# A change to a kernel

A Trainium2 kernel in raw Bass. Each change is traced through the code before it is run; then its result is given, and at the end why.

## The inputs

From the reference program:

~~~python
kernel_name = 'mk_cond_seq_d1_seqx_r4_96e6b1'
~~~

The reference program's inputs, by name, type and shape:

~~~text
x: float32 [8, 512, 256]
cond_1024: float32 [8, 256]
L0_cond_Wc: float32 [256, 1536]
L0_cond_bc: float32 [1536]
L0_cond_Wq: float32 [256, 256]
L0_cond_bq: float32 [256]
L0_cond_Wk: float32 [256, 256]
L0_cond_bk: float32 [256]
L0_cond_Wv: float32 [256, 256]
L0_cond_bv: float32 [256]
L0_cond_Wo: float32 [256, 256]
L0_cond_bo: float32 [256]
L0_cond_W1: float32 [256, 1024]
L0_cond_b1: float32 [1024]
L0_cond_W2: float32 [1024, 256]
L0_cond_b2: float32 [256]
~~~

## The kernel

This version passes the check below. Parts that the changes do not touch are left out, as marked.

~~~python
from contextlib import ExitStack
import concourse.bass as bass
from concourse import mybir
F32 = mybir.dt.float32
F32R = mybir.dt.float32r
BF16 = mybir.dt.bfloat16
ALU = mybir.AluOpType
ACT = mybir.ActivationFunctionType
AXX = mybir.AxisListType.X
NB, S, H = 8, 512, 256
NH, DH = 16, 16
MLP = 4 * H
P = 128
KC = H // P
TT = S // P
JT = MLP // P
NSLOT = 6
STACKED = 2 * NSLOT * 16
PART_SLOTS = (((0, 3, 5), (1, 4), (2,)), ((2, 4, 5), (1, 3), (0,)))
MROW = NSLOT * DH
KROWS = MROW + 2
G = 4
NG = NH // G
STEPS = NG * TT
EPS = 1e-5
ORDER = (0, 2, 1, 3)
QK_BANKS = (4, 5, 2, 3)
DOWN_BANK = 2
MOD_BANKS = (1, 6, 7)
# ... lines 30 to 36 stand in the diff
NEW_BLOCKS = (0,) * 6 + (4,) * (STEPS - 6)
OLD_TURN = 5
def max_banks(*stretches):
    used, bank_of, back = {}, [], []
    for n, banks in enumerate(banks for banks, blocks in stretches for _ in range(blocks)):
        bank = min(banks, key=lambda b: used.get(b, -1))
        bank_of.append(bank)
        back.append(n - used[bank] if bank in used else 0)
        used[bank] = n
    return tuple(bank_of), tuple(back)
def attention(blocks):
    for s, n in enumerate(blocks):
        alone = n if s < 2 or s % TT == 1 else min(n, 2) if s % TT == 2 else 0
# ... lines 50 to 58 stand in the diff
def dit_block(nc, x, c, Wc, bc, Wq, bq, Wk, bk, Wv, bv, Wo, bo, W1, b1, W2, b2, out,
              c6_scr, y_scr, r_scr):
    with ExitStack() as ctx:
        def sb(name, shape, dt=F32):
            return ctx.enter_context(nc.sbuf_tensor(name, shape, dt))
        def sem(name):
            return ctx.enter_context(nc.semaphore(name))
        ps = ctx.enter_context(nc.psum_tensor("ps", [P, 8, 512], F32))
        wqkvo = [sb(f"wqkvo_{n}", [P, 4, KC, H], F32R) for n in ("hi", "lo")]
        w1 = [sb(f"w1_{n}", [P, KC, MLP], F32R) for n in ("hi", "lo")]
        w2 = [sb(f"w2_{n}", [P, JT, H], F32R) for n in ("hi", "lo")]
# ... lines 70 to 72 left out
        bqk = bias_t[:, 0:2 * KC].rearrange("p (n c) -> p n c", n=2)
        bv_t = bias_t[:, 2 * KC:3 * KC]
        b1_t = bias_t[:, 3 * KC:]
        ident = sb("ident", [P, P])
        mhalf = sb("mhalf", [P, TT])
        warm = sb("warm", [P, 2])
        mod = sb("mod", [P, 12, NB])
# ... lines 80 to 88 left out
        zl = [sb(f"zl{n}", [P, KC, S], F32R) for n in (1, 2)]
        qst = [sb(f"qst{n}", [P, NH, S], BF16) for n in (0, 1)]
# ... lines 91 to 96 stand in the diff
        mrow = sb("mrow", [NH, 2, S], BF16)
        prob = sb("prob", [P, 2, G, S])
        prob_flat = prob[:].rearrange("p n g s -> p (n g s)")
        parts = prob_flat[:, 0:6 * S].bitcast(BF16).rearrange("p (j n s) -> p j n s", j=4, n=3)
        rest = prob_flat[:, 6 * S:8 * S].rearrange("p (n s) -> p n s", n=2)
# ... lines 102 to 113 left out
        hh = sb("hh", [P, HR, S], F32R)
        hl = sb("hl", [P, HR, S], F32R)
# ... lines 116 to 125 stand in the diff
        xa_loaded, xb_loaded = sem("xa_loaded"), sem("xb_loaded")
        xd_loaded = sem("xd_loaded")
# ... lines 128 to 131 left out
        xn_done = [sem(f"xn_done{n}") for n in (1, 2)]
        tp_done = [sem(f"tp_done{n}") for n in (1, 2)]
        z_done = [sem(f"z_done{n}") for n in (1, 2)]
        zh_done = [sem(f"zh_done{n}") for n in (1, 2)]
# ... lines 136 to 142 stand in the diff
        v_done = sem("v_done")
        vaug_done = sem("vaug_done")
# ... lines 145 to 181 left out
        def runs(i, lag):
            return not isinstance(i, int) or 0 <= i + lag < NB
        def later(i, lag, n):
            return not isinstance(i, int) or i + lag >= n
        def final(b):
            return isinstance(b, int) and b == NB - 1
        def z_of(n, b):
            return rb if n == 1 and final(b) else z[n]
        def zh_of(n, b):
            return zh[0] if final(b) else zh[n]
# ... lines 192 to 197 left out
        def x1_of(b):
            return xa if final(b) else x1
        def at(b, n):
            return isinstance(b, int) and b == n
# ... lines 202 to 217 stand in the diff
        @block.sync
        def _(sp):
            sp.dma_start(stage[0:NB, 1, 0:H], c).then_inc(c_loaded, 16)
            sp.dma_start(xa[:], x[0].rearrange("(t p) f -> p t f", p=P)).then_inc(xa_loaded, 16)
            for k in range(KC):
                sp.dma_start(wc_half[k][:, 0:2 * H], Wc[k * P:(k + 1) * P, 0:2 * H]).then_inc(wc_loaded[0], 16)
# ... lines 224 to 235 left out
            for k in range(KC):
                sp.dma_start(wc_half[k][:, 2 * H:], Wc[k * P:(k + 1) * P, 2 * H:]).then_inc(wc_loaded[1], 16)
# ... lines 238 to 248 stand in the diff
            def step(i, par):
                if runs(i, 2) and not early(i):
                    b = i + 2
                    sp.wait_ge(tp_done[0], b)
                    sp.dma_start(xa[:], x[bass.ds(b, 1)].rearrange("o (t p) f -> p (o t) f", p=P)).then_inc(xa_loaded, 16)
                if runs(i, 0):
                    if later(i, 0, 1):
                        sp.wait_ge(x1_done, i)
                    sp.dma_start(xd[:], x[bass.ds(i, 1)].rearrange("o (t p) f -> p (o t) f", p=P)).then_inc(xd_loaded, 16)
                    sp.dma_start(ga[:], c6_scr[bass.ds(i, 1), G1 * H:(G1 + 1) * H].broadcast_to([P, H])).then_inc(ga_loaded, 16)
                if runs(i, -1):
                    if later(i, -1, 1):
                        sp.wait_ge(o_gated, i - 1)
                    sp.dma_start(gm[:], c6_scr[bass.ds(i - 1, 1), G2 * H:(G2 + 1) * H].broadcast_to([P, H])).then_inc(gm_loaded, 16)
                def load_maxima(stack, first, last, loaded):
                    for n in range(2):
                        sp.dma_start(stack[MROW + n:MROW + n + 1, first:last, :], mrow[0:last - first, n, :]).then_inc(loaded, 16)
# ... lines 266 to 268 left out
                if runs(i, 0):
# ... lines 270 to 273 left out
                        sp.wait_ge(y_written[n], 32 * i + 32)
                    sp.dma_start(den, y_scr[:, DH, :].rearrange("h (a s) -> h a s", s=NH * S // P)).then_inc(den_loaded, 16)
# ... lines 276 to 287 stand in the diff
                    sp.wait_ge(c6_written, 16)
                    sp.wait_ge(mod_turned, 2)
                    sp.wait_ge(bias_turned, 1)
                    sp.wait_ge(w_split, 2)
                    sp.wait_ge(vo_split, 2)
# ... lines 293 to 310 stand in the diff
                    sp.wait_ge(half_rows, 2)
                    load_maxima(qst[1 - par], 0, NH // 2, half_loaded)
                elif runs(i, 1):
                    sp.wait_ge(mrow_done, 2 * i + 4)
                    load_maxima(qst[1 - par], 0, NH, m_loaded)
                if runs(i, -1):
                    sp.wait_ge(o_done, i)
                    sp.dma_start(out[bass.ds(i - 1, 1)].rearrange("o (t p) f -> p (o t) f", p=P), osb[:]).then_inc(out_written, 16)
            schedule(step, sp)
            sp.wait_ge(out_written, 16 * NB)
        @block.gpsimd
        def _(pool):
            pool.memset(ident[:], 0.0).then_inc(ident_set, 1)
            pool.wait_ge(ident_set, 1)
            pool.affine_select(out=ident[:], in_=ident[:], compare_op=ALU.not_equal, fill=1.0, base=0,
                               pattern=[[-1, P]], channel_multiplier=1).then_inc(ident_set, 1)
# ... lines 327 to 340 stand in the diff
                pool.tensor_tensor(wqkvo[1][:, w].rearrange("p n c f -> p (n c f)"), stage[:, 0, 1024:2048],
                                   wqkvo[0][:, w].rearrange("p n c f -> p (n c f)").bitcast(F32), ALU.subtract).then_inc(vo_split, 1)
            def norm(n, b):
                pool.wait_ge(stat_done[n], 3 * b + 3)
# ... lines 345 to 350 stand in the diff
                    norm(1, i - 1)
                if runs(i, 2) and later(i, 2, 2):
                    norm(0, i + 2)
                if early(i) and not later(i, 2, 1):
                    norm(0, 0)
                    value_weights()
# ... lines 357 to 362 stand in the diff
                    pool.wait_ge(gb2_done, i)
                    pool.wait_ge(xn_done[1], i)
                    pool.tensor_tensor(x1_of(i - 1)[:], x1_of(i - 1)[:], gbias.unsqueeze(1).broadcast_to([P, TT, H]),
                                       ALU.add).then_inc(x1g_done, 1)
                if runs(i, -1) and not final(i - 1):
# ... lines 368 to 393 stand in the diff
                        pool.wait_ge(hh_done, JT * b + j + 1)
                        pool.tensor_tensor(hl[:, j % HR, :], hb[:, j % HB, :], hh[:, j % HR, :].bitcast(F32), ALU.subtract).then_inc(hl_done, 1)
                        if final(i) and j == LN2_AT:
# ... lines 397 to 401 left out
        def _(act):
            act.wait_ge(warm_set, 1)
            act.wait_ge(c_turned, 1)
            act.activation(z[0][:, 0, 0:KC * NB], ps[:, 0, 0:KC * NB], ACT.Exp, scale=-1.0).then_inc(c_exp, 1)
            act.wait_ge(const_set, 1)
            act.activation(kst[0][MROW:KROWS, :, :], mhalf[MROW:KROWS, 0:1].unsqueeze(2).broadcast_to([KROWS - MROW, NH, S]), ACT.Copy,
                           scale=2.0).then_inc(krows_set, 1)
            def load_table(func):
                act.activation(warm[:, 1:2], warm[:, 0:1], func)
            def modulate(n, b, banks, shift, scale):
                act.wait_ge(tp_done[n], b + 1)
                if n == 1 and later(b, 3, 3) and (not isinstance(b, int) or b + 3 < NB):
                    act.wait_ge(zl_done[0], b + 4)
                if n == 0 and later(b, -4, 0):
                    act.wait_ge(hl_done, JT * (b - 3))
                if n == 1 and final(b):
                    act.wait_ge(yn_done, NB)
                elif n == 1 and later(b, -1, 0):
# ... lines 420 to 428 stand in the diff
                    act.wait_ge(y_written[g % 2], 32 * b + 16)
                elif later(b, 0, 1):
                    act.wait_ge(yn_done, b)
                act.activation(ysb[:, g % 2, :], ps[:, 4 + g % 2, :], ACT.Copy).then_inc(y_evac, 1)
            def step(i, par):
                if runs(i, 0):
                    for m in range(KC):
                        act.wait_ge(stack_loaded[m], STACKED * (i + 2) if runs(i, 1) else STACKED * NB)
                    for s in range(STEPS):
                        for p in range(2):
# ... lines 439 to 443 left out
                            act.activation(prob[:, s % 2, 2 * p:2 * p + 2, :], ps[:, 2 * p:2 * p + 2, :], ACT.Exp,
                                           scale=1.0 / DH).then_inc(exp_done, 1)
# ... lines 446 to 451 left out
                if early(i) and not later(i, 2, 1):
                    act.wait_ge(wqkvo_loaded[1], 32)
                    act.activation(wqkvo[0][:, 2:4].rearrange("p n c f -> p (n c f)"), stage[:, 0, 1024:2048], ACT.Copy).then_inc(vo_split, 1)
# ... lines 455 to 458 left out
                if runs(i, 2):
                    b = i + 2
                    for n, j in enumerate(ORDER):
# ... lines 462 to 464 left out
                        if later(i, 2, 1) and not runs(i, 0):
# ... lines 466 to 479 stand in the diff
                        load_table(ACT.Gelu)
                    for j in range(JT):
# ... lines 482 to 484 left out
                        else:
                            act.wait_ge(zl_done[1], i)
                        act.activation(hb[:, j % HB, :], ps[:, 4 + j % 2, :], ACT.Gelu, bias=b1_t[:, j:j + 1]).then_inc(gelu_done, 1)
# ... lines 488 to 493 left out
        def _(pe):
            def three(out_, ah, al, bh, bl, start, stop=True):
# ... lines 496 to 501 stand in the diff
                m = pe.transpose(ps[:, 0, k * NB:(k + 1) * NB], stage[0:NB, 1, k * P:(k + 1) * P], ident[0:NB, 0:NB])
# ... lines 503 to 510 left out
            def turn_modulation(turn, first, last):
                pe.wait_ge(c6_added, turn)
# ... lines 513 to 524 stand in the diff
                    for t in range(TT):
                        m = pe.transpose(ps[:, bank + k, t * P:(t + 1) * P], xn_of(n, b)[:, t, k * P:(k + 1) * P], ident[:])
                m.then_inc(tp_done[n], 1)
            block_at = [0]
# ... lines 529 to 533 left out
            def whole(out, weights, moving):
                return pe.matmul(out, weights, moving, start=True, stop=True)
            spare_used = {}
# ... lines 537 to 543 stand in the diff
                    block_at[0] = (n + 1) % (NH * TT)
                    h, t = n // TT, n % TT
                    if back[n]:
                        pe.wait_ge(max_done, 64 * (i + 1) + n - back[n] + 1)
                    if t == 0 and h % 8 == 0:
                        pe.wait_ge(stack_loaded[h // 8], STACKED * (i + 2))
                    if n == 0:
                        if later(i, 1, 1):
                            pe.wait_ge(mrow_done, 2 * (i + 1))
# ... lines 553 to 558 stand in the diff
                    if bank == 4:
# ... lines 560 to 581 left out
            def first_transposed(b, par, p):
                if p == 0:
                    if later(b, 0, 1):
# ... lines 585 to 590 stand in the diff
                transposed_scores(b, par, 0, p)
            def step(i, par):
                has_b, has_c, has_a, has_mlp = runs(i, 1), runs(i, 0), runs(i, 2), runs(i, -1)
# ... lines 594 to 600 stand in the diff
                    pe.wait_ge(vaug_done, 2 * (i + 2) if has_b else 2 * NB)
                    for s in range(STEPS):
                        old, new = c_blocks(i, s)
# ... lines 604 to 618 left out
                        if s > TT and s % TT == 2 and has_b:
                            pe.wait_ge(y_evac, NG * i + s // TT)
                        between(2, old + new)
# ... lines 622 to 630 stand in the diff
                if early(i) and has_b:
                    pe.wait_ge(mod_set, 3)
                scores(i, par, turn_blocks(i)[0])
                if has_mlp and not final(i - 1):
                    transposes(1, i - 1, 0)
                scores(i, par, turn_blocks(i)[1])
# ... lines 637 to 642 stand in the diff
                            if m == 0 and has_c:
                                pe.wait_ge(y_evac, NG * (i + 1) + w - 1)
                                spare_free(4 + w)
                            for k in range(KC):
                                if m == 0 and w == 0:
                                    pe.wait_ge(zh_done[0], 2 * b + k + 1)
# ... lines 649 to 651 left out
                        pe.wait_ge(zl_done[0], b + 1)
# ... lines 653 to 660 left out
                        pe.wait_ge(vo_split, 2)
# ... lines 662 to 667 stand in the diff
                                      wqkvo[0][:, 2, k, :], wqkvo[1][:, 2, k, :], k == 0 and t % 2 == 0)
                        if t % 2:
                            m.then_inc(v_done, 1)
                        scores(i, par, v_blocks(i)[t])
                    if not later(i, 2, 1):
                        turn_modulation(2, 4, 12)
# ... lines 674 to 679 stand in the diff
                            first_transposed(i + 1, 1 - par, 0)
                        f = slice(t * P, (t + 1) * P)
                        for k in range(KC):
# ... lines 683 to 691 stand in the diff
                        f = slice(t * P, (t + 1) * P)
                        for k in range(KC):
                            m = pe.matmul(ps[:, bank + t // 2, (t % 2) * H:(t % 2 + 1) * H], yl[:, k, f], wqkvo[0][:, 3, k, :],
# ... lines 695 to 697 left out
                if has_mlp:
                    b = i - 1
                    def up(j):
                        if j >= 2:
                            pe.wait_ge(gelu_done, JT * b + j - 1)
                        else:
                            if j == 0:
                                pe.wait_ge(zh_done[1], 2 * i)
# ... lines 706 to 716 left out
                        if j == 0:
                            pe.wait_ge(zl_done[1], i)
                        for k in range(KC):
                            m = pe.matmul(ps[:, 4 + j % 2, :], w1[0][:, k, f], zl_of(1, b)[:, k, :], start=False, stop=k == KC - 1)
                        m.then_inc(w1_done, 1)
                    def down(j):
# ... lines 723 to 728 stand in the diff
                            f = slice(t * P, (t + 1) * P)
                            m = three(ps[:, DOWN_BANK + t // 2, (t % 2) * H:(t % 2 + 1) * H], hh[:, j % HR, f], hl[:, j % HR, f],
                                      w2[0][:, j, :], w2[1][:, j, :], j == 0 and t % 2 == 0, j == JT - 1)
# ... lines 732 to 735 left out
                    for j in range(JT):
# ... lines 737 to 742 left out
                        if final(i) and j == WO_AT:
                            wo_products(6)
                        if final(i) and j == TURN_AT:
# ... lines 746 to 757 stand in the diff
                    elif has_a:
# ... lines 759 to 762 left out
        def _(dve):
# ... lines 764 to 767 left out
            dve.reciprocal(z[0][:, 0, 64:64 + KC * NB], e).then_inc(silu_done, 1)
            dve.wait_ge(silu_done, 2)
            dve.tensor_tensor(yc[:, 1, 0:KC * NB], ps[:, 0, 0:KC * NB], z[0][:, 0, 64:64 + KC * NB], ALU.mult).then_inc(silu_done, 1)
            def statistics(n, b, src, t):
                if t == 0:
                    if later(b, 0, 1):
                        dve.wait_ge(xn_done[n], b)
# ... lines 775 to 778 left out
                    else:
                        dve.wait_ge(xa_loaded, 16 if at(b, 0) else 16 * b)
# ... lines 781 to 813 left out
            def set_modulation(turn, first, last, scale):
                dve.wait_ge(mod_turned, turn)
                dve.tensor_copy(mod[:, first:last, :].rearrange("p n b -> p (n b)"), ps[:, 0, 64 + first * NB:64 + last * NB]).then_inc(mod_set, 1)
                dve.wait_ge(mod_set, 2 * turn - 1)
                dve.tensor_scalar(mod[:, 2 * scale:2 * scale + 2, :], mod[:, 2 * scale:2 * scale + 2, :], 1.0, None, ALU.add).then_inc(mod_set, 1)
            def query_weights():
                w = slice(0, 2)
                src = stage[:, 0, 0:1024]
                dve.wait_ge(wqkvo_loaded[0], 32)
                dve.tensor_copy(wqkvo[0][:, w].rearrange("p n c f -> p (n c f)"), src).then_inc(w_split, 1)
                dve.wait_ge(w_split, 1)
                dve.tensor_tensor(wqkvo[1][:, w].rearrange("p n c f -> p (n c f)"), src,
                                  wqkvo[0][:, w].rearrange("p n c f -> p (n c f)").bitcast(F32), ALU.subtract).then_inc(w_split, 1)
# ... lines 827 to 835 left out
            dve.tensor_copy(bias_t[:], ps[:, 1, 0:3 * KC + JT]).then_inc(bias_set, 1)
            dve.wait_ge(bias_set, 1)
            block_at = [0]
            def row_max(i, blocks):
                if not runs(i, 1):
                    return
                banks, _ = max_of(i + 1)
                for _ in range(blocks):
                    n = block_at[0]
                    block_at[0] = (n + 1) % (NH * TT)
                    if n == 0 and later(i, 1, 1):
                        dve.wait_ge(mt_done, i + 1)
# ... lines 848 to 859 stand in the diff
                    return
                if turned is mt_done:
# ... lines 862 to 868 left out
                dve.tensor_copy(mrow[0:heads, 0, :], ps[0:heads, bank, :]).then_inc(done, 1)
                dve.wait_ge(done, 2 * (i + 1) + 1)
                dve.tensor_tensor(mrow[0:heads, 1, :], ps[0:heads, bank, :], mrow[0:heads, 0, :], ALU.subtract).then_inc(done, 1)
            def step(i, par):
                has_b, has_c, has_a, has_mlp = runs(i, 1), runs(i, 0), runs(i, 2), runs(i, -1)
# ... lines 874 to 876 left out
                for s in range(STEPS):
                    old, new = c_blocks(i, s)
                    for n in range(max(4, old)):
# ... lines 880 to 883 left out
                        if n < 2:
# ... lines 885 to 887 left out
                            if has_a and later(i, 2, 2):
                                for k in ln1.get(s, ())[n:n + 1]:
# ... lines 890 to 916 stand in the diff
                for n in range(4):
                    if n == 3:
# ... lines 919 to 925 stand in the diff
                        row_max(i, qk_blocks(i)[n])
                row_max(i, sum(v_blocks(i)[2:4]))
                if has_a and not later(i, 2, 1):
# ... lines 929 to 932 left out
                def y_norm(part):
# ... lines 934 to 937 left out
                    if part == 1:
                        dve.wait_ge(v_done, 2 * (i + 3) if has_a else 2 * NB)
# ... lines 940 to 949 left out
                def residual(wo_out):
# ... lines 951 to 954 left out
                    dve.tensor_tensor(x1_of(i)[:], wo_out.rearrange("p n (t f) -> p (n t) f", t=2),
                                      ga[:].unsqueeze(1).broadcast_to([P, TT, H]), ALU.mult).then_inc(x1_gated, 1)
                    dve.wait_ge(x1_gated, i + 1)
                    dve.tensor_tensor(x1_of(i)[:], x1_of(i)[:], xd[:], ALU.add).then_inc(x1_done, 1)
                if has_mlp:
                    b = i - 1
                    row_max(i, UP_BLOCKS[0])
                    for j in range(JT):
# ... lines 963 to 984 left out
                        if final(i) and j == LN2_AT + 1:
# ... lines 986 to 992 stand in the diff
                                      gm[:].unsqueeze(1).broadcast_to([P, TT, H]), ALU.mult).then_inc(o_gated, 1)
# ... lines 994 to 1033 left out
~~~

## The check

Each version is built for the chip and then run in the instruction-level simulator with its race detector on. The run must end, and the outputs must be finite and agree with the reference within bounds. A version can fail by a data race, a semaphore race, a deadlock, NaN or inf, wrong values, a read of memory that it has not written, or a refusal by the build. The simulator fills memory that was never written with NaN and refuses most reads of bytes that still belong to an earlier tile.

## Change 1, to the kernel above

~~~diff
--- before.py
+++ after.py
@@ -30,7 +30,7 @@
 C_BLOCKS = (1, 1) + (3,) * (STEPS - 4) + (4, 3)
 TURN_BLOCKS, QK_BLOCKS, V_BLOCKS = (1, 1), (0, 1, 0, 1), (0, 1, 0, 1)
 UP_BLOCKS, DOWN_BLOCKS = (1, 1, 1), (2, 2, 2, 2, 2, 0, 0, 0)
-EARLY_TURN, EARLY_QK, EARLY_V = (0, 4), (0, 2, 0, 2), (1, 1, 1, 1)
+EARLY_FIRST, EARLY_TURN, EARLY_QK, EARLY_V = 2, (0, 2), (0, 2, 0, 2), (1, 1, 1, 1)
 assert sum(map(sum, (C_BLOCKS, TURN_BLOCKS, QK_BLOCKS, V_BLOCKS, UP_BLOCKS, DOWN_BLOCKS))) == NH * TT
 HALF, EXTRA = NH * TT // 2, 8
 OLD_BLOCKS = (4,) * 6 + (0,) * (STEPS - 6)
@@ -50,9 +50,10 @@
         yield (6, 7), alone
         yield (6, 7, 5 - (s - 1) // TT % 2), n - alone
 MAX_FIRST = max_banks(((6, 7, 0, 1), HALF + 2), ((6, 7), EXTRA - 2), *attention(OLD_BLOCKS))
-MAX_SECOND = max_banks(*attention(NEW_BLOCKS), ((6, 7), NH * TT - sum(NEW_BLOCKS)))
+MAX_SECOND = max_banks(*attention(NEW_BLOCKS), ((6, 7, 0, 1), NH * TT - sum(NEW_BLOCKS)))
 MAX_STEADY = max_banks(*attention(C_BLOCKS), ((6, 7), NH * TT - sum(C_BLOCKS)))
 assert HALF + EXTRA + sum(OLD_BLOCKS) == NH * TT and OLD_TURN < STEPS // 2
+IDLE_START, IDLE_ATTENTION = (10, 2, 3, 6), (10, 8)
 WO_AT, LN2_AT, TURN_AT = 2, 5, 5
 HB, HR = 2, 3
 SH1, SC1, G1, SH2, SC2, G2 = range(6)
@@ -91,6 +92,7 @@
         kst = [sb(f"kst{n}", [P, NH, S], BF16) for n in (0, 1)]
         stage = qst[1][:].rearrange("p h s -> p (h s)").bitcast(F32).rearrange("p (n f) -> p n f", n=2)
         mlp_stage = kst[1][:].rearrange("p h s -> p (h s)").bitcast(F32)
+        w_mlp_high, w_mlp_low = ([w1[n][:].rearrange("p c f -> p (c f)"), w2[n][:].rearrange("p c f -> p (c f)")] for n in (0, 1))
         vaug = [sb(f"vaug{n}", [P, TT, NH, 2 * DH]) for n in (0, 1)]
         wc_half = [v[:].rearrange("p t h d -> p (t h d)")[:, 0:6 * H] for v in vaug]
         mx = sb("mx", [P, TT, NH])
@@ -116,10 +118,12 @@
         osb = xn[1]
         c_loaded, bc_loaded, bias_loaded = sem("c_loaded"), sem("bc_loaded"), sem("bias_loaded")
         wc_loaded = [sem("wc_loaded_first"), sem("wc_loaded_rest")]
-        wqkvo_loaded, wmlp_loaded = [sem(f"wqkvo_loaded_{n}") for n in ("qk", "vo")], sem("wmlp_loaded")
+        wqkvo_loaded, wmlp_loaded = [sem(f"wqkvo_loaded_{n}") for n in ("qk", "vo")], [sem(f"wmlp_loaded_{n}") for n in (1, 2)]
+        row_biases_loaded, low_split, ones_set = sem("row_biases_loaded"), sem("low_split"), sem("ones_set")
         w_split, vo_split, mlp_split = sem("w_split"), sem("vo_split"), sem("mlp_split")
         c6_written, warm_set = sem("c6_written"), sem("warm_set")
         const_set, ident_set, krows_set = sem("const_set"), sem("ident_set"), sem("krows_set")
+        krows_copied = sem("krows_copied")
         c_turned, c_exp, silu_done = sem("c_turned"), sem("c_exp"), sem("silu_done")
         c6_done, c6_added, mod_turned, mod_set = sem("c6_done"), sem("c6_added"), sem("mod_turned"), sem("mod_set")
         bias_turned, bias_set = sem("bias_turned"), sem("bias_set")
@@ -136,7 +140,7 @@
         zl_done = [sem(f"zl_done{n}") for n in (1, 2)]
         qk_done = sem("qk_done")
         part_h = sem("part_h")
-        rest_done = sem("rest_done")
+        rest_done, rest_set = sem("rest_done"), sem("rest_set")
         part_m = sem("part_m")
         part_l = sem("part_l")
         stack_loaded = [sem(f"stack_loaded{m}") for m in range(KC)]
@@ -202,16 +206,18 @@
         def turn_blocks(i):
             return EARLY_TURN if early(i) else TURN_BLOCKS
         def qk_blocks(i):
-            return EARLY_QK if early(i) else QK_BLOCKS
+            return QK_BLOCKS if later(i, 0, 1) else EARLY_QK
         def v_blocks(i):
-            return EARLY_V if early(i) else V_BLOCKS
+            return V_BLOCKS if later(i, 0, 1) else EARLY_V
         def max_of(b):
             return MAX_STEADY if later(b, 0, 2) else MAX_SECOND if later(b, 0, 1) else MAX_FIRST
         def c_blocks(i, s):
             return (OLD_BLOCKS[s], NEW_BLOCKS[s]) if isinstance(i, int) and i == 0 else (0, C_BLOCKS[s])
         def tail_blocks(i):
             new = NEW_BLOCKS if isinstance(i, int) and i == 0 else C_BLOCKS
-            return NH * TT - sum(map(sum, (new, TURN_BLOCKS, QK_BLOCKS, V_BLOCKS)))
+            return NH * TT - sum(map(sum, (new, TURN_BLOCKS, qk_blocks(i), v_blocks(i))))
+        def spared(b):
+            return at(b, 1) or at(b, 2)
         def early(i):
             return isinstance(i, int) and i < 0
         block = ctx.enter_context(nc.Block())
@@ -238,11 +244,11 @@
             qkvo_weights(2, Wv, wqkvo_loaded[1])
             qkvo_weights(3, Wo, wqkvo_loaded[1])
             sp.dma_start(mlp_stage[:, 0:2048].rearrange("p (c f) -> p c f", c=KC), W1.rearrange("(c p) f -> p c f", p=P))\
-                .then_inc(wmlp_loaded, 16)
+                .then_inc(wmlp_loaded[0], 16)
             sp.dma_start(mlp_stage[:, 2048:4096].rearrange("p (c f) -> p c f", c=JT), W2.rearrange("(c p) f -> p c f", p=P))\
-                .then_inc(wmlp_loaded, 16)
+                .then_inc(wmlp_loaded[1], 16)
             for d, b in ((bo_b, bo), (b2_b, b2)):
-                sp.dma_start(d[:], b.rearrange("(o f) -> o f", o=1).broadcast_to([P, H])).then_inc(wmlp_loaded, 16)
+                sp.dma_start(d[:], b.rearrange("(o f) -> o f", o=1).broadcast_to([P, H])).then_inc(row_biases_loaded, 16)
             def modulation_rows():
                 sp.wait_ge(c6_added, 2)
                 sp.dma_start(c6_scr[:], stage[0:NB, 1, 256:256 + 6 * H]).then_inc(c6_written, 16)
@@ -276,12 +282,12 @@
                     sp.wait_ge(xg_done, i + 1)
                     for k in range(KC):
                         sp.dma_start(yc[:, k, :], y_scr[8 * k:8 * k + 8, 0:DH, :]).then_inc(yc_loaded, 16)
-                def fill_stack(b, n):
+                def fill_stack(b, n, which=(0, 1, 2)):
                     j = ORDER[n]
                     w, m = divmod(j, KC)
                     stack = (qst, kst)[w][par]
-                    for part, ready in enumerate((part_h, part_m, part_l)):
-                        sp.wait_ge(ready, 4 * b + n + 1)
+                    for part in which:
+                        sp.wait_ge((part_h, part_m, part_l)[part], 4 * b + n + 1)
                         for slot in PART_SLOTS[w][part]:
                             sp.dma_start(stack[slot:MROW:NSLOT, 8 * m:8 * m + 8, :], parts[:, j, part, :]).then_inc(stack_loaded[m], 16)
                 if early(i) and later(i, 2, 1):
@@ -293,18 +299,22 @@
                 if runs(i, 2):
                     fill_stack(i + 2, 0)
                     if early(i) and later(i, 2, 1):
-                        sp.wait_ge(const_set, 5)
+                        sp.wait_ge(low_split, 4)
+                        sp.wait_ge(krows_set, 1)
+                        sp.dma_start(kst[1][MROW:KROWS, :, :], kst[0][MROW:KROWS, :, :]).then_inc(krows_copied, 16)
                     fill_stack(i + 2, 1)
                 if runs(i, 0):
                     sp.wait_ge(rec_done, i + 1)
                     sp.dma_start(r_scr.rearrange("h (a s) -> (h a) s", s=NH * S // P), rec).then_inc(r_written, 16)
                 if runs(i, 2):
-                    fill_stack(i + 2, 2)
-                    fill_stack(i + 2, 3)
+                    fill_stack(i + 2, 2, (0,))
                 if runs(i, 0):
                     sp.wait_ge(r_written, 16 * i + 16)
                     for k in range(KC):
                         sp.dma_start(rb[:, k, :], r_scr[8 * k:8 * k + 8].unsqueeze(1).broadcast_to([8, DH, S])).then_inc(rb_loaded, 16)
+                if runs(i, 2):
+                    fill_stack(i + 2, 2, (1, 2))
+                    fill_stack(i + 2, 3)
                 if early(i) and not later(i, 2, 1):
                     modulation_rows()
                 if early(i) and runs(i, 1):
@@ -327,14 +337,11 @@
             pool.memset(warm[:], 0.0).then_inc(warm_set, 1)
             pool.memset(mhalf[:], -0.5).then_inc(const_set, 1)
             pool.wait_ge(const_set, 1)
-            def mlp_weights():
-                pool.wait_ge(mlp_split, 2)
-                pool.tensor_tensor(w1[1][:].rearrange("p c f -> p (c f)"), mlp_stage[:, 0:2048],
-                                   w1[0][:].rearrange("p c f -> p (c f)").bitcast(F32), ALU.subtract).then_inc(const_set, 1)
-                pool.tensor_tensor(w2[1][:].rearrange("p c f -> p (c f)"), mlp_stage[:, 2048:4096],
-                                   w2[0][:].rearrange("p c f -> p (c f)").bitcast(F32), ALU.subtract).then_inc(const_set, 1)
-                pool.wait_ge(const_set, 5)
-                pool.memset(kst[1][MROW:KROWS, :, :], -1.0).then_inc(const_set, 1)
+            def mlp_weights(n):
+                pool.wait_ge(mlp_split, n + 1)
+                for f in (slice(0, 1024), slice(1024, 2048)):
+                    pool.tensor_tensor(w_mlp_low[n][:, f], mlp_stage[:, 2048 * n:][:, f], w_mlp_high[n][:, f].bitcast(F32), ALU.subtract)\
+                        .then_inc(low_split, 1)
             def value_weights():
                 w = slice(2, 4)
                 pool.wait_ge(vo_split, 1)
@@ -345,6 +352,7 @@
                 pool.tensor_tensor(rstd[n][:], vare[n][:], mhalf[:], ALU.pow).then_inc(rstd_done[n], 1)
             def z_lo(n, b):
                 pool.wait_ge(zh_done[n], 2 * b + 2)
+                pool.wait_ge(z_done[n], 2 * b + 2)
                 pool.tensor_tensor(zl[n][:], z[n][:], zh[n][:].bitcast(F32), ALU.subtract).then_inc(zl_done[n], 1)
             def step(i, par):
                 if runs(i, -1) and not final(i - 1):
@@ -357,6 +365,7 @@
                     norm(0, 1)
                 def add_b2():
                     pool.wait_ge(gm_loaded, 16 * i)
+                    pool.wait_ge(row_biases_loaded, 32)
                     pool.wait_ge(yh_done, i)
                     pool.wait_ge(yl_done, i)
                     pool.tensor_tensor(gbias, gm[:], b2_b[:], ALU.mult).then_inc(gb2_done, 1)
@@ -368,26 +377,33 @@
                     add_b2()
                 if runs(i, 0):
                     pool.wait_ge(ga_loaded, 16 * i + 16)
+                    pool.wait_ge(row_biases_loaded, 32)
                     if later(i, 0, 1):
                         pool.wait_ge(x1g_done, i)
                     pool.tensor_tensor(gbias, ga[:], bo_b[:], ALU.mult).then_inc(gbo_done, 1)
                     pool.wait_ge(gbo_done, i + 1)
                     pool.wait_ge(xd_loaded, 16 * i + 16)
                     pool.tensor_tensor(xd[:], xd[:], gbias.unsqueeze(1).broadcast_to([P, TT, H]), ALU.add).then_inc(xg_done, 1)
+                if early(i) and later(i, 2, 1):
+                    pool.wait_ge(xn_done[0], 2)
+                    mlp_weights(0)
+                    pool.wait_ge(zl_done[0], 2)
+                    mlp_weights(1)
                 if runs(i, 2):
                     b = i + 2
                     for n, j in enumerate(ORDER):
                         if n == 2 and runs(i, -1):
                             z_lo(1, i - 1)
+                        pool.wait_ge(rest_done, 4 * b + n + 1)
+                        if spared(b):
+                            pool.tensor_tensor(rest[:, n % 2, :], rest[:, n % 2, :], parts[:, j, 0, :], ALU.subtract).then_inc(rest_set, 1)
+                            pool.wait_ge(rest_set, 4 * (b - 1) + n + 1)
                         pool.wait_ge(part_m, 4 * b + n + 1)
-                        pool.wait_ge(rest_done, 4 * b + n + 1)
                         pool.tensor_tensor(parts[:, j, 2, :], rest[:, n % 2, :], parts[:, j, 1, :], ALU.subtract).then_inc(part_l, 1)
                     if early(i) and later(i, 2, 1):
-                        mlp_weights()
-                    elif early(i):
                         pool.wait_ge(c6_done, 2)
                         for n in range(2):
-                            pool.memset(vaug[n][:, :, :, DH:], 1.0).then_inc(const_set, 1)
+                            pool.memset(vaug[n][:, :, :, DH:], 1.0).then_inc(ones_set, 1)
                 if runs(i, -1):
                     b = i - 1
                     for j in range(JT):
@@ -420,9 +436,10 @@
                     act.wait_ge(hl_done, JT * b)
                 if n == 0 and later(b, 0, 1):
                     act.wait_ge(zl_done[0], b)
-                for k in range(KC):
-                    act.activation(z_of(n, b)[:, k, :], ps[:, banks + k, :], ACT.Identity, bias=mod[:, 2 * shift + k, bass.ds(b, 1)],
-                                   scale=mod[:, 2 * scale + k, bass.ds(b, 1)]).then_inc(z_done[n], 1)
+                for out, done in ((zh_of(n, b), zh_done[n]), (z_of(n, b), z_done[n])):
+                    for k in range(KC):
+                        act.activation(out[:, k, :], ps[:, banks + k, :], ACT.Identity, bias=mod[:, 2 * shift + k, bass.ds(b, 1)],
+                                       scale=mod[:, 2 * scale + k, bass.ds(b, 1)]).then_inc(done, 1)
             def evacuate_y(b, g):
                 act.wait_ge(pv_done, STEPS * b + TT * g + TT)
                 if g >= 2:
@@ -466,14 +483,17 @@
                             act.wait_ge(stack_loaded[j % KC], STACKED * b)
                         act.activation(parts[:, j, 0, :], ps[:, QK_BANKS[n], :], ACT.Identity,
                                        bias=bqk[:, j // 2, j % 2:j % 2 + 1]).then_inc(part_h, 1)
+                        if spared(b):
+                            act.wait_ge(part_l, 4 * b + n - 1)
+                            act.activation(rest[:, n % 2, :], ps[:, QK_BANKS[n], :], ACT.Identity,
+                                           bias=bqk[:, j // 2, j % 2:j % 2 + 1]).then_inc(rest_done, 1)
+                        if at(b, 0) and n % 2:
+                            act.wait_ge(wmlp_loaded[n // 2], 16)
+                            act.activation(w_mlp_high[n // 2], mlp_stage[:, 2048 * (n // 2):2048 * (n // 2 + 1)], ACT.Copy).then_inc(mlp_split, 1)
                     for n in range(2):
                         act.wait_ge(v_done, 2 * b + n + 1)
                         act.activation(vaug[par][:, 2 * n:2 * n + 2, :, 0:DH],
                                        ps[:, 4 + n, :].rearrange("p (t h d) -> p t h d", t=2, d=DH), ACT.Copy).then_inc(vaug_done, 1)
-                if early(i) and not later(i, 2, 1):
-                    act.wait_ge(wmlp_loaded, 64)
-                    act.activation(w1[0][:].rearrange("p c f -> p (c f)"), mlp_stage[:, 0:2048], ACT.Copy).then_inc(mlp_split, 1)
-                    act.activation(w2[0][:].rearrange("p c f -> p (c f)"), mlp_stage[:, 2048:4096], ACT.Copy).then_inc(mlp_split, 1)
                 if runs(i, -1):
                     b = i - 1
                     if not final(b):
@@ -496,6 +516,9 @@
                 for n, (a, b) in enumerate(((ah, bh), (ah, bl), (al, bh))):
                     m = pe.matmul(out_, a, b, start=start and n == 0, stop=stop and n == 2, skip_group_check=True)
                 return m
+            def idle(products, bank):
+                for _ in range(products):
+                    pe.matmul(ps[:, bank, 0:P], ident[:], ident[:], start=True, stop=True)
             pe.wait_ge(ident_set, 2)
             pe.wait_ge(c_loaded, 16)
             for k in range(KC):
@@ -513,12 +536,15 @@
                 for n in range(first, last):
                     m = pe.transpose(ps[:, 0, 64 + n * NB:64 + (n + 1) * NB], stage[0:NB, 1, 256 + n * P:256 + (n + 1) * P], ident[0:NB, 0:NB])
                 m.then_inc(mod_turned, 1)
+            idle(IDLE_START[0], 7)
             pe.wait_ge(silu_done, 3)
             modulation((0,))
+            idle(IDLE_START[1], 7)
             turn_modulation(1, 0, 4)
             pe.wait_ge(bias_loaded, 64)
             nb = 3 * KC + JT
             pe.transpose(ps[:, 1, 0:nb], stage[0:nb, 1, 1792:1920], ident[0:nb, 0:nb]).then_inc(bias_turned, 1)
+            idle(IDLE_START[2], 7)
             def transposes(n, b, bank):
                 pe.wait_ge(xn_done[n], b + 1)
                 for k in range(KC):
@@ -537,7 +563,7 @@
             def spare_free(bank):
                 if bank in spare_used:
                     pe.wait_ge(max_done, spare_used.pop(bank))
-            def scores(i, par, blocks, product=whole):
+            def scores(i, par, blocks, product=whole, copy=None):
                 banks, back = max_of(i + 1)
                 for _ in range(blocks if runs(i, 1) else 0):
                     n = block_at[0]
@@ -553,6 +579,8 @@
                     if banks[n] in (4, 5):
                         spare_used[banks[n]] = 64 * (i + 1) + n + 1
                     product(ps[:, banks[n], :], qst[1 - par][0:MROW, h, t * P:(t + 1) * P], kst[1 - par][0:MROW, h, :]).then_inc(s_done, 1)
+                    if copy is not None:
+                        whole(ps[:, copy, :], qst[1 - par][0:MROW, h, t * P:(t + 1) * P], kst[1 - par][0:MROW, h, :])
             def turn_maxima(i, first=0, last=NH, turned=mt_done, bank=6):
                 if runs(i, 1):
                     pe.wait_ge(max_done, 64 * (i + 1) + TT * last)
@@ -585,6 +613,8 @@
                         pe.wait_ge(m_loaded, 32 * (b + 1))
                     else:
                         pe.wait_ge(half_loaded, 32)
+                    if at(b, 1):
+                        pe.wait_ge(krows_copied, 16)
                     pe.wait_ge(part_l, 4 * (b + 2) if runs(b, 1) else 4 * NB)
                 elif later(b, 0, 2):
                     pe.wait_ge(o_gated, b - 1)
@@ -594,7 +624,7 @@
                 others = (lambda n: 0) if early(i) else (lambda n: n)
                 if has_c:
                     if not later(i, 0, 1):
-                        pe.wait_ge(const_set, 6)
+                        pe.wait_ge(ones_set, 2)
                         pe.wait_ge(krows_set, 1)
                         for p in range(2):
                             first_transposed(i, par, p)
@@ -622,9 +652,13 @@
                         if s == OLD_TURN and not later(i, 0, 1):
                             turn_maxima(i - 1, NH // 2, NH)
                     pe.wait_ge(exp_done, 32 * (i + 1))
+                if early(i) and has_b:
+                    pe.wait_ge(mod_turned, 2)
+                    scores(i, par, EARLY_FIRST)
                 if has_a:
                     if later(i, 2, 1) and not has_c:
                         pe.wait_ge(rest_done, 4 * (i + 2))
+                    pe.wait_ge(part_m, 4 * (i + 2))
                     transposes(0, i + 2, 2)
                 if has_c:
                     pv(i, par, STEPS - 1)
@@ -637,6 +671,7 @@
                 if has_a:
                     b = i + 2
                     if not later(i, 2, 1):
+                        idle(IDLE_START[3], 7)
                         pe.wait_ge(w_split, 2)
                     for m in range(2):
                         for w in range(2):
@@ -662,6 +697,7 @@
                     for t in range(TT):
                         if t % 2 == 0:
                             pe.wait_ge(rest_done, 4 * b + t // 2 + 1)
+                            pe.wait_ge(part_m, 4 * b + t // 2 + 1)
                         for k in range(KC):
                             f = slice(t * P, (t + 1) * P)
                             m = three(ps[:, 4 + t // 2, (t % 2) * H:(t % 2 + 1) * H], zh[0][:, k, f], zl[0][:, k, f],
@@ -674,6 +710,9 @@
                 else:
                     scores(i, par, others(sum(QK_BLOCKS + V_BLOCKS)))
                 def wo_products(bank):
+                    if not has_mlp:
+                        for p in range(2):
+                            first_transposed(i + 1, 1 - par, p)
                     pe.wait_ge(yh_done, i + 1)
                     for t in range(TT):
                         if t == TT // 2 and has_mlp and not final(i):
@@ -683,9 +722,7 @@
                             for n in range(2):
                                 pe.matmul(ps[:, bank + t // 2, (t % 2) * H:(t % 2 + 1) * H], yh[:, k, f], wqkvo[n][:, 3, k, :],
                                           start=k == 0 and n == 0 and t % 2 == 0, stop=False, skip_group_check=True)
-                    if not final(i):
-                        if not has_mlp:
-                            first_transposed(i + 1, 1 - par, 0)
+                    if has_mlp and not final(i):
                         first_transposed(i + 1, 1 - par, 1)
                     pe.wait_ge(yl_done, i + 1)
                     for t in range(TT):
@@ -723,6 +760,7 @@
                         pe.wait_ge(hl_done, JT * b + j + 1)
                         if j == 0:
                             pe.wait_ge(rest_done, 4 * (i + 3) if has_a else 4 * NB)
+                            pe.wait_ge(part_m, 4 * (i + 3) if has_a else 4 * NB)
                             if final(b):
                                 pe.wait_ge(o_gated, b)
                         for t in range(TT):
@@ -746,12 +784,21 @@
                             pe.wait_ge(x1_gated, NB)
                             transposes(1, i, 6)
                 elif early(i):
-                    scores(i, par, HALF + 2 - block_at[0])
+                    if has_b:
+                        pe.wait_ge(rest_done, 4 * b + 3)
+                        pe.wait_ge(part_m, 4 * b + 3)
+                    scores(i, par, HALF + 2 - block_at[0], whole, 2)
                     turn_maxima(i, 0, NH // 2, half_turned, 4)
-                    scores(i, par, EXTRA - 2)
+                    scores(i, par, EXTRA - 2, whole, 2)
+                    if has_b:
+                        idle(IDLE_ATTENTION[0], 2)
                 else:
-                    scores(i, par, tail_blocks(i))
+                    if has_a:
+                        pe.wait_ge(rest_done, 4 * b + 3)
+                        pe.wait_ge(part_m, 4 * b + 3)
+                    scores(i, par, tail_blocks(i), whole, 2)
                     turn_maxima(i)
+                    idle(IDLE_ATTENTION[1], 2)
                 if has_c and not final(i):
                     if has_mlp:
                         pe.wait_ge(gelu_done, JT * i)
@@ -848,12 +895,9 @@
                     dve.wait_ge(s_done, 64 * (i + 1) + n + 1)
                     h, t = n // TT, n % TT
                     dve.tensor_reduce(mx[:, t, h:h + 1], ps[:, banks[n], :], AXX, ALU.max).then_inc(max_done, 1)
-            def z_hi(n, b):
-                for k in range(KC):
-                    dve.wait_ge(z_done[n], 2 * b + k + 1)
-                    dve.tensor_copy(zh_of(n, b)[:, k, :], z_of(n, b)[:, k, :]).then_inc(zh_done[n], 1)
             def z_lo(n, b):
                 dve.wait_ge(zh_done[n], 2 * (b + 1))
+                dve.wait_ge(z_done[n], 2 * (b + 1))
                 dve.tensor_tensor(zl_of(n, b)[:], z_of(n, b)[:], zh_of(n, b)[:].bitcast(F32), ALU.subtract).then_inc(zl_done[n], 1)
             def maxima_rows(i, heads=NH, turned=mt_done, done=mrow_done, bank=6):
                 if not runs(i, 1):
@@ -890,27 +934,28 @@
                                     norm_piece(0, i + 2, xa, k)
                     if s == OLD_TURN and has_c and not later(i, 0, 1):
                         maxima_rows(i - 1, NH // 2)
+                if early(i):
+                    row_max(i, EARLY_FIRST)
                 row_max(i, turn_blocks(i)[0])
                 if has_a:
-                    z_hi(0, i + 2)
                     z_lo(0, i + 2)
                 if has_a and not later(i, 2, 1):
                     for t in range(TT):
                         statistics(0, 1, x1, t)
                     variance(0, 1)
                 row_max(i, turn_blocks(i)[1])
-                if has_mlp and not final(i - 1):
-                    z_hi(1, i - 1)
-                    if not has_a:
-                        z_lo(1, i - 1)
+                if has_mlp and not final(i - 1) and not has_a:
+                    z_lo(1, i - 1)
                 def rest_of(b, n):
                     j = ORDER[n]
                     dve.wait_ge(part_h, 4 * b + n + 1)
+                    if spared(b):
+                        dve.wait_ge(rest_done, 4 * b + n + 1)
                     dve.scalar_tensor_tensor(out=parts[:, j, 1, :], in0=ps[:, QK_BANKS[n], :], scalar=bqk[:, j // 2, j % 2:j % 2 + 1],
                                              in1=parts[:, j, 0, :], op0=ALU.add, op1=ALU.subtract).then_inc(part_m, 1)
+                    if spared(b):
+                        return
                     if n >= 2:
-                        dve.wait_ge(part_l, 4 * b + n - 1)
-                    elif early(i) and later(i, 2, 1):
                         dve.wait_ge(part_l, 4 * b + n - 1)
                     dve.scalar_tensor_tensor(out=rest[:, n % 2, :], in0=ps[:, QK_BANKS[n], :], scalar=bqk[:, j // 2, j % 2:j % 2 + 1],
                                              in1=parts[:, j, 0, :], op0=ALU.add, op1=ALU.subtract).then_inc(rest_done, 1)
@@ -919,7 +964,7 @@
                         row_max(i, qk_blocks(i)[3] + sum(v_blocks(i)[0:2]))
                     if has_a:
                         rest_of(i + 2, n)
-                    if n == 3 and has_c:
+                    if n == 2 and has_c:
                         dve.wait_ge(den_loaded, 16 * (i + 1))
                         dve.reciprocal(rec, den).then_inc(rec_done, 1)
                     if n < 3:
@@ -986,7 +1031,6 @@
                             for t in range(TT):
                                 normalise(1, i, xa, t)
                         if final(i) and j == JT - 1:
-                            z_hi(1, i)
                             z_lo(1, i)
                     dve.wait_ge(w2_done, JT * i)
                     dve.tensor_tensor(osb[:], ps[:, DOWN_BANK:DOWN_BANK + 2, :].rearrange("p n (t f) -> p (n t) f", t=2),
~~~

### Trace

1. Inventory, in diff order.
- Tables: `EARLY_FIRST` 2, `EARLY_TURN` (0, 2); the `MAX_SECOND` tail gains banks 0 and 1; idle counts.
- `w_mlp_high`/`w_mlp_low` views of w1 and w2.
- Semaphores: `wmlp_loaded` split in two; new `row_biases_loaded`, `low_split`, `ones_set`, `krows_copied`, `rest_set`.
- `qk_blocks`/`v_blocks` give the early tables at i=0 too; `spared(b)` for b=1, 2.
- SP: separate load semaphores, `fill_stack` by part, a DMA of kst rows 96–97, rb loads moved earlier.
- Pool: `mlp_weights(n)` in halves, `z_lo` also waits on z_done, rest fix-up, ones memset moved to i=-1.
- ACT: modulate writes zh, then z; writes rest for spared blocks; MLP copies inside the b=0 loop.
- PE: idle products in banks 7 and 2, `EARLY_FIRST` scores, score copies into bank 2, part_m waits, both first_transposed first when there is no MLP.
- DVE: z_hi removed, rest_of shortened, reciprocal at n == 2.

2. Block counts. At i=-1 PE issues 2+0+2 turn, 4 qk and 4 v blocks: 12, as before (0+4+4+4). DVE adds `row_max(i, EARLY_FIRST)` at the matching place. At i=0 `NEW_BLOCKS` sums to 40, leaving 24: 2 turn, 4 qk, 4 v, tail 14 by `tail_blocks`, which now calls the functions. DVE's n == 3 takes qk[3]+v[0]+v[1]=4 blocks; PE issues these before the t=2 wait for rest_done 4b+2, and rest_of(b,1) is already past. No cycle. The DVE tail call is left out.

3. Do the two early scores hit bank 0, whose mod_set wait comes later? `min(banks, key=used)` over (6,7,0,1) gives n=0→6, n=1→7. Banks 6 and 7 held modulation; `pe.wait_ge(mod_turned, 2)` follows turn 2, which waited for c6_added 2. Blocks 2 and 3, in banks 0 and 1, still come after mod_set 3.

4. Banks 0 and 1 in the i=0 tail: PE has waited `exp_done, 32 * (i + 1)`, so ACT's exp reads are over, and no transposes(1) run at i=0. Next writer is first_transposed(1, p=0), behind m_loaded 64, which follows mrow_done, mt_done and all max_done. Ordered.

5. Modulate. ACT now writes zh itself. Who still reads old zh[0]? PE's q, k, v products of b-1 precede transposes(n, b) in PE order, and ACT waits tp_done[n] b+1; matmuls complete in program order (the Trainium skill, TensorE page). The DVE subtract is covered by `act.wait_ge(zl_done[0], b)`. For n=1, PE waits zl_done[1] in `up(0)` before the next transposes. Final block: zh[0] with zh_done[1], reached after tp_done[1] 8. zh_done counts remain 2 per block.

6. ACT now reads transposed banks 2 and 3 after zh_done has risen. Does PE refill them too soon? The first qk product goes to bank 4, and `pe.wait_ge(zl_done[0], b + 1)` comes within the products; zl needs z_done 2b+2, so the second read has ended before bank 2 is written. The exact place among lines 649–653 is partly left out, but the line precedes the V part, and low halves must be read from zl there. `z_lo` on both engines waits for both counters.

7. Spared blocks, b=1. ACT n=0 waits part_l 3, n=1 waits 4, n=2 waits 5, n=3 waits 6: always Pool's last reader of slot n%2 (b=0 n=2 is part_l 3). Pool waits rest_done 5, subtracts parts 0, rest_set 1 = 4·0+0+1; waits part_m 5; writes part 2. b=2: rest_set 5 to 8. The value is full minus high minus middle, as before.
DVE and ACT both read bank QK_BANKS[n]; the Trainium skill's PSUM page says simultaneous reads by two engines collide. `dve.wait_ge(rest_done, 4 * b + n + 1)` puts DVE after ACT's second read.

8. rest_done now has two incrementers. DVE's b=0 gives 1–4; ACT's 5 needs qk_done of b=1, after PE's wait for rest_done 4. ACT gives 5–12. DVE's 13 at b=3 comes after DVE itself waited for 12 in rest_of(2, 3). Every switch is ordered. Overwriting rest at b=3 n=0: exp at i=1 waited stack_loaded 3·192, hence part_l 12.

9. PE against ACT's longer bank reads. V waits rest_done and part_m 4b+1 at t=0 for bank 4, 4b+2 at t=2 for bank 5. Bank 2 copies at i=-1 wait 7 for both counters, which is n=2 of b=1, bank 2; at i=0, 11. Bank 3 is next written by first_transposed p=1, after p=0's part_l 8 (or 12). At i=-2 scores issues nothing, so no copy runs there. Idle bank 7 is PE-only before modulation fills it; the place of that later modulation call is left out. ident is behind ident_set 2.

10. MLP weights. ACT at b=0 n=1 waits wmlp_loaded[0] 16, n=3 wmlp_loaded[1] 16; Pool waits mlp_split 1 and 2, four halves give low_split 4. SP waits 4 and krows_set 1 before touching kst[1], so staging bytes are dead. The DMA copies -0.5·2 = -1 rows; `first_transposed` waits krows_copied 16 at b=1. PE's first read of w1/w2 at i=1 is behind that chain also. bo_b and b2_b: both Pool readers wait 32.

11. Pool hang at i=-1? It waits xn_done[0] 2 and zl_done[0] 2 before part_l 5. These need norm(0,1), earlier on Pool, transposes(0,1) behind rest_done 4 and part_m 4, and stack_loaded[0] 192 for the two early scores, filled from b=0. None needs part_l 5. Then c6_done 2 and ones; PE waits ones_set 2 at i=0.

12. SP order: fill 2 part 0 needs part_h 4b+3; then r_written from rec, now after DVE n=2, which needs den_loaded, issued earlier by SP. rb's former readers precede rec on DVE. No cycle. In wo_products(i=0) the moved p=1 needs only p=0's waits; m_loaded comes from turn_maxima, issued before, and yh_done needs nothing from these products. The bank argument sits in omitted lines.

13. Operands: new ACT, Pool and DMA operands are SBUF, ACT reading PSUM is allowed, Pool never touches PSUM; about six more semaphores and no new buffer. Nothing found breaks. The riskiest access is ACT's second PSUM read for rest beside DVE's read of the same bank, closed by `dve.wait_ge(rest_done, 4 * b + n + 1)`. The remaining doubt lies in buffers declared in omitted lines. The version is expected to pass.

Verdict before the run: it passes the check (chance of passing: 81 in 100).

### Result

The version passed the check. It also gave the right result on a Trainium2 chip.

## Why change 1 passed

A near version failed with a semaphore race:

~~~text
SemaphoreRace: The program ends on core 0 but no engine of the core is ordered after these semaphore increments. Wait for each on core 0 before the program ends (a plain Pool drain also waits for Pool's own DMAs):
  semaphore $120 krows_copied: SP (I-126) (incremented it to 16)
~~~

From that version to this one (the hunks that bear on the fault; 13 others are left out):

~~~diff
--- before.py
+++ after.py
@@ -604,4 +614,6 @@
                     else:
                         pe.wait_ge(half_loaded, 32)
+                    if at(b, 1):
+                        pe.wait_ge(krows_copied, 16)
                     pe.wait_ge(part_l, 4 * (b + 2) if runs(b, 1) else 4 * NB)
                 elif later(b, 0, 2):
~~~

The easiest place to break was the new copy of the -1.0 rows into `kst[1][MROW:KROWS, :, :]`. The old version used a Pool memset there. Now a DMA on SP writes them, `.then_inc(krows_copied, 16)`, and SP itself never waits on that semaphore. The increment needs a consumer, and `if at(b, 1):` with `pe.wait_ge(krows_copied, 16)` in `first_transposed` is the only printed one. PE calls it with b=1 from `wo_products` at i=0, for p=0, whose branch holds the wait, and then p=1, before the other products, since `has_mlp` is false there; the call of `wo_products` itself at i=0 is in left-out lines.

The near version lacks exactly that wait. Its message names `krows_copied`, incremented to 16 by SP (I-126), with no engine ordered after it at program end. The rule, that some engine must be ordered after a DMA's increment like this one before the program ends, comes from the message. The code gives a second reason: the `stack_loaded` waits count other DMAs, and on the Trainium skill's DMA page the ordering that a kernel author has is the DMA's own completion semaphore, so this wait shows directly that the rows have landed. Whether PE would in fact read them early without it is not shown: the message names no such pair.

The other new risk, ACT and DVE on one QK bank for spared blocks, is ordered by `dve.wait_ge(rest_done, 4 * b + n + 1)`.

The trace in hindsight. The forecast was right. Step 10 decided it: it found the row copy and closed it with "`first_transposed` waits krows_copied 16 at b=1", though only as ordering for the reads; it did not name the need to consume the increment before the program ends. Steps 6, 8, 9 and 12 leaned partly on left-out lines: where the low-half wait sits, the `qk_done` wait on ACT, the later modulation call, and the readers of `rb` and banks in `wo_products`. The pass settles those doubts for the simulator's check only; the chip result says the values came out right.

To carry over. When a memset is replaced by a DMA with its own new semaphore, find the engine that waits for its full 16, both before the first read of those bytes and so that the increment is consumed before the program ends.
